# A change to a kernel

A Trainium2 kernel in Tile. Each change is traced through the code before it is run; then its result is given, and at the end why.

## The inputs

From the reference program:

~~~python
kernel_name = 'mk_prb_d1_jaxref_r4_55c6e7'
~~~

The reference program's inputs, by name, type and shape:

~~~text
L0_attn_hidden_states: float32 [4, 2048, 256]
L0_attn_Wq: float32 [256, 256]
L0_attn_Wk: float32 [256, 256]
L0_attn_Wv: float32 [256, 256]
L0_attn_conv_q: float32 [256, 4]
L0_attn_conv_k: float32 [256, 4]
L0_attn_conv_v: float32 [256, 4]
L0_attn_W_init: float32 [1, 16, 16, 16]
L0_attn_ln_gamma: float32 [16]
L0_attn_ln_beta: float32 [16]
L0_attn_Wg: float32 [256, 256]
L0_attn_Wo: float32 [256, 256]
L0_ffn_Wr: float32 [256, 16]
L0_ffn_br: float32 [16]
L0_ffn_W1: float32 [16, 256, 256]
L0_ffn_b1: float32 [16, 256]
L0_ffn_g1: float32 [16, 256]
L0_ffn_be1: float32 [16, 256]
L0_ffn_W2: float32 [16, 256, 256]
L0_ffn_b2: float32 [16, 256]
~~~

## The kernel

This version passes the check below.

~~~python
from contextlib import ExitStack
import concourse.bass as bass
import concourse.tile as tile
from concourse import mybir
from concourse.masks import make_identity
from concourse._compat import with_exitstack
FP = mybir.dt.float32
I32 = mybir.dt.int32
AF = mybir.ActivationFunctionType
ALU = mybir.AluOpType
AX = mybir.AxisListType
PSUM = bass.MemoryType.PSUM
DRAM = bass.MemoryType.DRAM
PE = mybir.EngineType.PE
DVE = mybir.EngineType.DVE
P = 128
LN_EPS = 1e-5
L2_EPS = 1e-12
@with_exitstack
def titans_moe_kernel(
    ctx: ExitStack,
    tc: tile.TileContext,
    x, Wq, Wk, Wv, conv_q, conv_k, conv_v, W_init, ln_gamma, ln_beta, Wg, Wo,
    Wr, br, W1, b1, g1, be1, W2, b2,
    out,
):
    nc = tc.nc
    B, L, D = x.shape
    N = B * L
    H = W_init.shape[1]
    DK = W_init.shape[2]
    E = Wr.shape[1]
    KS = conv_q.shape[1]
    HALO = KS - 1
    BLK = 512
    NB = N // BLK
    BPB = L // BLK
    NC = BLK // P
    NTT = N // P
    HH = H // 2
    NS = (2 * N + E * (P - 1)) // P
    xf = x.rearrange("b l d -> (b l) d")
    of = out.rearrange("b l d -> (b l) d")
    SPLIT = 12
    LANES = 3
    const = ctx.enter_context(tc.tile_pool(name="const", bufs=1))
    keep = ctx.enter_context(tc.tile_pool(name="keep", bufs=1))
    stp = ctx.enter_context(tc.tile_pool(name="stp", bufs=2))
    dram = ctx.enter_context(tc.tile_pool(name="dram", bufs=1, space=DRAM))
    pmm = ctx.enter_context(tc.tile_pool(name="pmm", bufs=6, space=PSUM))
    po = ctx.enter_context(tc.tile_pool(name="po", bufs=1, space=PSUM))
    pst = ctx.enter_context(tc.tile_pool(name="pst", bufs=1, space=PSUM))
    def bank():
        return pmm.tile([P, BLK], FP, name="mm")
    RW = D + 1
    xn_d = dram.tile([N, D], FP, name="xn_d")
    NQ = -(-NS // LANES)
    xs_d = dram.tile([P * NQ * LANES, RW], FP, name="xs_d")
    y_d = dram.tile([2 * N + LANES * P, D], FP, name="y_d")
    res_d = dram.tile([SPLIT * BLK, D], FP, name="res_d")
    XB = 2 * BLK
    LATE = (NB - SPLIT) * XB
    SCR = NB * XB
    WSZ = E * 2 * D
    BIG = max(LATE + 2 * WSZ + E * D, SCR + 10 * XB)
    big = keep.tile([P, BIG], FP, name="big")
    SCRN = BIG - SCR
    assert SPLIT % BPB == 0
    scr = big[:, SCR:]
    TAIL = SCRN - 4 * BLK
    osq, sqq = (
        scr[:, TAIL + z * 2 * BLK : TAIL + (z + 1) * 2 * BLK].rearrange(
            "p (o t) -> p o t", o=2
        )
        for z in range(2)
    )
    def at(off, n):
        return big[:, off : off + n]
    def block_at(i):
        return (i - SPLIT) * XB if i >= SPLIT else LATE + i * XB
    xnT = [at(block_at(i), XB).rearrange("p (a t) -> p a t", a=2) for i in range(NB)]
    w1 = at(LATE, WSZ).rearrange("p (e k) -> p e k", e=E)
    w2 = at(LATE + WSZ, WSZ).rearrange("p (e k) -> p e k", e=E)
    b1b = at(LATE + 2 * WSZ, E * D).rearrange("p (e k) -> p e k", e=E)
    def load_w(w, src, j, n, eng):
        es = slice(j * n, (j + 1) * n)
        eng.dma_start(
            out=w[:, es, :].rearrange("p e (a o) -> p e a o", a=2),
            in_=src[es].rearrange("e (a p) o -> p e a o", p=P),
        )
    def load_b1(j):
        es = bass.ts(j, E // 2)
        nc.sync.dma_start(
            out=b1b[:, es, :].rearrange("p e o -> p (e o)"),
            in_=b1[es].rearrange("e o -> (e o)").partition_broadcast(P),
        )
    ident = const.tile([P, P], FP, name="ident")
    make_identity(nc, ident)
    nhalf = const.tile([P, NC], FP, name="nhalf")
    nc.gpsimd.memset(nhalf, -0.5)
    row_i = const.tile([P, NTT, 2], I32, name="row_i")
    nc.gpsimd.iota(row_i, pattern=[[2 * P, NTT], [1, 2]], base=0, channel_multiplier=2)
    pos_i = const.tile([P, 2, NTT], I32, name="pos_i")
    wts = const.tile([P, 2, NTT], FP, name="wts")
    et_i = const.tile([1, NS], I32, name="et_i")
    g1T = const.tile([P, E, 4], FP, name="g1T")
    wr = const.tile([P, 2, E], FP, name="wr")
    brT = const.tile([E, 1], FP, name="brT")
    wT = {}
    def load_weight(n, w, eng):
        j = len(wT)
        wl = at(block_at(NB - 1 - j // 2) + j % 2 * 2 * D, 2 * D).rearrange(
            "p (o i) -> p o i", o=2
        )
        wT[n] = const.tile([P, 2, D], FP, name=f"w{n}T")
        eng.dma_start(out=wl, in_=w.rearrange("(o p) i -> p o i", p=P))
        return wl
    def turn_weight(n, wl):
        pw = bank()
        for a in range(2):
            for o in range(2):
                nc.tensor.transpose(
                    pw[:, a * D + o * P : a * D + (o + 1) * P],
                    wl[:, o, bass.ts(a, P)], ident,
                )
        nc.scalar.copy(wT[n].rearrange("p a o -> p (a o)"), pw)
    cw = {n: const.tile([P, 2, KS], FP, name=f"c{n}") for n in "kqv"}
    bd = const.tile([P, P], FP, name="bd")
    nc.gpsimd.memset(bd, 1.0)
    bd3 = bd.rearrange("p (h d) -> p h d", d=DK)
    nc.gpsimd.affine_select(
        out=bd3, in_=bd3, pattern=[[-DK, HH], [0, DK]], compare_op=ALU.is_ge,
        fill=0.0, base=0, channel_multiplier=1,
    )
    nc.gpsimd.affine_select(
        out=bd3, in_=bd3, pattern=[[DK, HH], [0, DK]], compare_op=ALU.is_ge,
        fill=0.0, base=DK - 1, channel_multiplier=-1,
    )
    cz = const.tile([P, P], FP, name="cz")
    nc.gpsimd.memset(cz, 1.0)
    nc.gpsimd.affine_select(
        out=cz, in_=cz, pattern=[[1, P]], compare_op=ALU.is_ge,
        fill=0.0, base=0, channel_multiplier=-1,
    )
    ex = const.tile([P, NC, 2, P], FP, name="ex")
    exf = ex.rearrange("p c o q -> p (c o q)")
    nc.gpsimd.memset(exf, 1.0)
    ex3 = exf.rearrange("p (c h d) -> p c h d", c=NC, d=DK)
    nc.gpsimd.affine_select(
        out=ex3, in_=ex3, pattern=[[-32, NC], [-1, H], [0, DK]],
        compare_op=ALU.is_equal, fill=0.0, base=0, channel_multiplier=1,
    )
    tiny = const.tile([P, 1], FP, name="tiny")
    nc.gpsimd.memset(tiny, LN_EPS * L2_EPS)
    tiny2 = const.tile([P, 1], FP, name="tiny2")
    nc.gpsimd.memset(tiny2, L2_EPS)
    s0c = const.tile([P, 2, DK], FP, name="s0c")
    s0 = const.tile([P, 2, P], FP, name="s0")
    gb = const.tile([P, 2], FP, name="gb")
    def load_small():
        for n, w in (("k", conv_k), ("v", conv_v), ("q", conv_q)):
            nc.scalar.dma_start(out=cw[n], in_=w.rearrange("(a p) j -> p a j", p=P))
        nc.scalar.dma_start(
            out=s0c, in_=W_init[0].rearrange("(o h) k v -> (h k) o v", o=2)
        )
        for j, w in enumerate((ln_gamma, ln_beta)):
            for h in range(HH):
                nc.sync.dma_start(
                    out=gb[bass.ts(h, DK), j : j + 1],
                    in_=w.rearrange("(d o) -> d o", o=1),
                )
    hm = const.tile([P, HH], FP, name="hm")
    par = const.tile([P, 2], FP, name="par")
    cen = const.tile([P, P], FP, name="cen")
    hv = const.tile([P, 2, 2, 32], FP, name="hv")
    nc.gpsimd.memset(hv, 0.0)
    NVZ = 2
    vzs = [const.tile([P, 2 * H * 32], FP, name=f"vz{r}") for r in range(NVZ)]
    for t in vzs:
        nc.gpsimd.memset(t, 0.0)
    halo = {n: const.tile([P, 2, HALO], FP, name=f"halo_{n}") for n in "kqv"}
    for t in halo.values():
        nc.gpsimd.memset(t, 0.0)
    czb = cz.unsqueeze(1).to_broadcast([P, 4, P])
    bdb = bd.unsqueeze(1).to_broadcast([P, 2, P])
    def more_constants():
        for n in "kqv":
            nc.vector.tensor_scalar(
                cw[n][:, :, KS - 1], cw[n][:, :, KS - 1], 1.0, None, ALU.add
            )
        nc.vector.tensor_copy(hm, bd3[:, :, 0])
        nc.vector.tensor_reduce(par, hm.rearrange("p (r j) -> p j r", j=2), AX.X, ALU.add)
        nc.vector.scalar_tensor_tensor(cen, bd, -1.0 / DK, ident, ALU.mult, ALU.add)
        for o in range(2):
            for z, f in enumerate((1.0 / DK, LN_EPS)):
                nc.vector.tensor_scalar(
                    hv[:, z, o, bass.ts(o, HH)], hm, f, None, ALU.mult
                )
        s0m = const.tile([P, 2], FP, name="s0m")
        nc.vector.tensor_reduce(s0m, s0c, AX.X, ALU.add)
        nc.vector.scalar_tensor_tensor(
            s0c, s0m.unsqueeze(2).to_broadcast([P, 2, DK]), -1.0 / DK, s0c,
            ALU.mult, ALU.add,
        )
        for o in range(2):
            nc.vector.tensor_tensor(
                s0[:, o, :].rearrange("p (h d) -> p h d", d=DK), bd3,
                s0c[:, o, :].unsqueeze(1).to_broadcast([P, HH, DK]), ALU.mult,
            )
    TE = NTT * E
    logit = scr[:, 0:TE].rearrange("p (t e) -> p t e", e=E)
    XT = NC * D
    assert TE + 4 * XT + 2 * BLK <= SCRN
    def ln_load(i):
        o_ = TE + (i % 2) * 2 * XT
        xt = scr[:, o_ : o_ + XT].rearrange("p (c d) -> p c d", c=NC)
        nc.sync.dma_start(
            out=xt, in_=xf[bass.ts(i, BLK), :].rearrange("(c p) d -> p c d", p=P)
        )
    def ln(i, sp):
        rows = bass.ts(i, BLK)
        o_ = TE + (i % 2) * 2 * XT
        xt = scr[:, o_ : o_ + XT].rearrange("p (c d) -> p c d", c=NC)
        xn = scr[:, o_ + XT : o_ + 2 * XT].rearrange("p (c d) -> p c d", c=NC)
        o_ = TE + 4 * XT + (i % 2) * BLK
        lgT = scr[0:E, o_ : o_ + BLK]
        st = sp.tile([P, NC, 6], FP, name="st")
        mv = sp.tile([P, NC, 2], FP, name="mv")
        for c in range(NC):
            nc.vector.bn_stats(st[:, c, :], xt[:, c, :])
            nc.vector.bn_aggr(mv[:, c, :], st[:, c, :])
        ve = sp.tile([P, NC], FP, name="ve")
        nc.vector.tensor_scalar(ve, mv[:, :, 1], LN_EPS, None, ALU.add)
        rs = sp.tile([P, NC], FP, name="rs")
        nc.gpsimd.tensor_tensor(rs, ve, nhalf, ALU.pow)
        mr = sp.tile([P, NC], FP, name="mr")
        nc.vector.scalar_tensor_tensor(mr, mv[:, :, 0], -1.0, rs, ALU.mult, ALU.mult)
        for c in range(NC):
            nc.scalar.activation(
                xn[:, c, :], xt[:, c, :], AF.Identity,
                bias=mr[:, c : c + 1], scale=rs[:, c : c + 1],
            )
        nc.scalar.dma_start(
            out=xn_d[rows, :].rearrange("(c p) d -> p c d", p=P), in_=xn
        )
        if i + 2 < NB:
            ln_load(i + 2)
        for a in range(2):
            pt = bank()
            for c in range(NC):
                nc.tensor.transpose(
                    pt[:, bass.ts(c, P)], xn[:, c, bass.ts(a, P)], ident
                )
            nc.scalar.copy(xnT[i][:, a, :], pt)
        pl = bank()
        for a in range(2):
            nc.tensor.matmul(
                pl[0:E, :], wr[:, a, :], xnT[i][:, a, :], start=(a == 0), stop=(a == 1)
            )
        nc.scalar.activation(lgT, pl[0:E, :], AF.Identity, bias=brT)
        pt = bank()
        for c in range(NC):
            nc.tensor.transpose(
                pt[:, bass.ts(c, E)], lgT[:, bass.ts(c, P)], ident[:E, :E]
            )
        nc.vector.tensor_copy(
            logit[:, bass.ts(i, NC), :],
            pt[:, 0 : NC * E].rearrange("p (c e) -> p c e", e=E),
        )
    def routing(qp):
        room = {"at": TE, "end": 7 * TE}
        def take(n):
            o_ = room["at"]
            room["at"] += n
            assert room["at"] <= room["end"]
            return scr[:, o_ : o_ + n]
        def big_():
            return take(TE).rearrange("p (t e) -> p t e", e=E)
        t, l2, sa, tot = big_(), big_(), big_(), big_()
        oh = [big_(), big_()]
        room["end"] = TAIL
        def small():
            return take(NTT)
        def over_e(t):
            return t.unsqueeze(2).to_broadcast([P, NTT, E])
        iom = take(E)
        nc.gpsimd.iota(
            iom, pattern=[[1, E]], base=-E, channel_multiplier=0,
            allow_small_or_imprecise_dtypes=True,
        )
        iomb = iom.unsqueeze(1).to_broadcast([P, NTT, E])
        ones = take(P)
        nc.gpsimd.memset(ones, 1.0)
        tri = take(P)
        nc.gpsimd.affine_select(
            out=tri, in_=ones, pattern=[[1, P]], compare_op=ALU.is_gt,
            fill=0.0, base=0, channel_multiplier=-1,
        )
        io64 = take(NTT)
        nc.gpsimd.iota(
            io64, pattern=[[P, NTT]], base=0, channel_multiplier=0,
            allow_small_or_imprecise_dtypes=True,
        )
        ios = take(NS)[0:1, :]
        nc.gpsimd.iota(
            ios, pattern=[[1, NS]], base=0, channel_multiplier=0,
            allow_small_or_imprecise_dtypes=True,
        )
        def first_max(src, k):
            m = small()
            nc.vector.tensor_reduce(m, src, AX.X, ALU.max)
            yield
            nc.vector.tensor_tensor(t, src, over_e(m), ALU.is_equal)
            yield
            nc.vector.tensor_tensor(t, t, iomb, ALU.mult)
            yield
            ix = small()
            nc.vector.tensor_reduce(ix, t, AX.X, ALU.min)
            yield
            nc.vector.tensor_tensor(oh[k], iomb, over_e(ix), ALU.is_equal)
            yield
            return m
        m1 = yield from first_max(logit, 0)
        nc.vector.scalar_tensor_tensor(l2, oh[0], -3.0e38, logit, ALU.mult, ALU.add)
        yield
        m2 = yield from first_max(l2, 1)
        msk = l2
        nc.vector.tensor_tensor(msk, oh[0], oh[1], ALU.add)
        hb = NTT // 2
        for j in range(2):
            pt = bank()
            nc.tensor.matmul(
                pt, ones, msk[:, bass.ts(j, hb), :], start=True, stop=True
            )
            nc.scalar.copy(
                tot[:, bass.ts(j, hb), :], pt.rearrange("p (t e) -> p t e", e=E)
            )
        yield
        def scan(src, n, mk):
            cur, s, r = src, 1, 0
            while s < n:
                nxt = mk(r)
                nc.vector.tensor_copy(nxt[:, 0:s], cur[:, 0:s])
                nc.vector.tensor_tensor(
                    nxt[:, s:n], cur[:, s:n], cur[:, 0 : n - s], ALU.add
                )
                yield
                cur, s, r = nxt, 2 * s, r + 1
            return cur
        inc = yield from scan(tot, NTT, lambda r: (sa, t)[r % 2])
        cnt = take(E)
        nc.vector.tensor_copy(cnt, inc[:, NTT - 1, :])
        pos = sa
        nc.vector.tensor_tensor(pos, inc, tot, ALU.subtract)
        yield
        for j in range(2):
            pt = bank()
            nc.tensor.matmul(pt, tri, msk[:, bass.ts(j, hb), :], start=True, stop=True)
            nc.vector.tensor_tensor(
                pos[:, bass.ts(j, hb), :], pos[:, bass.ts(j, hb), :],
                pt.rearrange("p (t e) -> p t e", e=E), ALU.add,
            )
        yield
        cmpt = tot.rearrange("p t e -> p (t e)").rearrange("p (e t) -> p e t", e=E)
        nc.vector.tensor_tensor(
            cmpt, cnt.unsqueeze(2).to_broadcast([P, E, NTT]),
            io64.unsqueeze(1).to_broadcast([P, E, NTT]), ALU.is_gt,
        )
        yield
        nt = take(E)
        nc.vector.tensor_reduce(nt, cmpt, AX.X, ALU.add)
        yield
        tend = yield from scan(nt, E, lambda r: take(E))
        base = take(E)
        nc.vector.tensor_tensor(base, tend, nt, ALU.subtract)
        nc.vector.tensor_scalar(base, base, float(P), None, ALU.mult)
        nc.vector.tensor_tensor(
            pos, pos, base.unsqueeze(1).to_broadcast([P, NTT, E]), ALU.add
        )
        yield
        posf = take(2 * NTT).rearrange("p (k t) -> p k t", k=2)
        for k in range(2):
            nc.vector.tensor_tensor(t, pos, oh[k], ALU.mult)
            yield
            nc.vector.tensor_reduce(posf[:, k, :], t, AX.X, ALU.add)
            yield
        nc.vector.tensor_copy(pos_i, posf)
        yield
        room["at"], room["end"] = 2 * TE, 5 * TE
        nc.vector.tensor_tensor(t, logit, over_e(m1), ALU.subtract)
        nc.scalar.activation(t, t, AF.Exp)
        e2 = small()
        nc.vector.tensor_tensor(e2, m2, m1, ALU.subtract)
        nc.scalar.activation(e2, e2, AF.Exp)
        yield
        sm = small()
        nc.vector.tensor_reduce(sm, t, AX.X, ALU.add)
        yield
        p1 = small()
        nc.vector.reciprocal(p1, sm)
        p2 = small()
        nc.vector.tensor_tensor(p2, e2, p1, ALU.mult)
        den = small()
        nc.vector.tensor_tensor(den, p1, p2, ALU.add)
        nc.vector.tensor_scalar(den, den, 1e-9, None, ALU.max)
        rden = small()
        nc.vector.reciprocal(rden, den)
        nc.vector.tensor_tensor(wts[:, 0, :], p1, rden, ALU.mult)
        nc.vector.tensor_tensor(wts[:, 1, :], p2, rden, ALU.mult)
        yield
        le = take(NS * E)[0:1, :].rearrange("p (s e) -> p s e", e=E)
        nc.vector.tensor_tensor(
            le, ios.unsqueeze(2).to_broadcast([1, NS, E]),
            tend[0:1, :].unsqueeze(1).to_broadcast([1, NS, E]), ALU.is_ge,
        )
        yield
        et = take(NS)[0:1, :]
        nc.vector.tensor_reduce(et, le, AX.X, ALU.add)
        nc.vector.tensor_scalar(et_i, et, float(E - 1), None, ALU.min)
        yield
    def name(ins):
        return ins.ins if isinstance(ins, bass.BassInstruction) else ins
    def wait_for(ins, others):
        for o in others:
            tc.add_manual_dep(
                name(ins), o.name,
                mybir.DependencyInfo(
                    mybir.DependencyClass.Sync, mybir.DependencyReason.DATA
                ),
                reason="rows of several scatters",
            )
    def scatter_rows(done, dst, index, src):
        ins = nc.gpsimd.indirect_dma_start(
            out=dst[:, :],
            out_offset=bass.IndirectOffsetOnAxis(ap=index, axis=0),
            in_=src,
            in_offset=None,
        )
        tc.keep_in_program_order(ins)
        ins = name(ins)
        for j, o in enumerate(reversed(done)):
            if j != LANES - 1:
                tc.declare_no_dep(ins, o, reason="no two write the same row")
        if len(done) >= LANES:
            wait_for(ins, done[-LANES:][:1])
        done.append(ins)
    xs_done, y_done = [], []
    NXT = 7
    xt2 = [
        at(LATE + 3 * WSZ // 2 + j * 2 * RW, 2 * RW).rearrange("p (k w) -> p k w", k=2)
        for j in range(NXT)
    ]
    assert NXT * 2 * RW <= WSZ // 2 and LANES * RW <= XB
    empty = at(LATE, LANES * RW).rearrange("p (q w) -> p q w", q=LANES)
    def load_rows(g):
        t = xt2[g % NXT]
        nc.sync.dma_start(
            out=t[:, :, 0:D],
            in_=xn_d[bass.ts(g, P), :].unsqueeze(1).to_broadcast([P, 2, D]),
        )
    def scatter():
        for g in range(NXT):
            load_rows(g)
        for g in range(NTT):
            t = xt2[g % NXT]
            nc.gpsimd.tensor_copy(
                t[:, :, D : D + 1].bitcast(I32), row_i[:, g, :].unsqueeze(2)
            )
            for k in range(2):
                scatter_rows(xs_done, xs_d, pos_i[:, k, g : g + 1], t[:, k, :])
                if k == 1 and g + NXT < NTT:
                    load_rows(g + NXT)
                yield
    def empty_row():
        nc.gpsimd.memset(empty, 0.0)
        nc.gpsimd.iota(
            empty[:, :, D : D + 1].bitcast(I32), pattern=[[P, LANES], [1, 1]],
            base=2 * N, channel_multiplier=1,
        )
    A = {}
    G = {}
    state = {}
    todo = {"ln": 2, "route": None, "scatter": None}
    def tick():
        if todo["scatter"] is not None:
            if next(todo["scatter"], "end") == "end":
                todo["scatter"] = None
    def tick_behind(ins):
        if todo["scatter"] is not None:
            n = len(xs_done)
            tick()
            if len(xs_done) > n:
                wait_for(xs_done[-1], [name(ins)])
    def over_d(t, n):
        return t.unsqueeze(2).to_broadcast([P, n, DK])
    def values(t):
        return t.rearrange("p (a s d) -> p a s d", s=4, d=DK)[:, :, 0:4:3, :]
    def project(i, n, bp):
        a_ = A.setdefault(i, {})
        zT = bp.tile([P, 2, BLK], FP, name=f"{n}T", bufs=1 if n == "v" else 2)
        a_[n] = zT
        for o in range(2):
            pp = bank()
            for a in range(2):
                nc.tensor.matmul(
                    pp, wT[n][:, a, bass.ts(o, P)], xnT[i][:, a, :],
                    start=(a == 0), stop=(a == 1),
                )
            raw = bp.tile([P, HALO + BLK], FP, name="raw")
            nc.scalar.copy(raw[:, 0:HALO], halo[n][:, o, :])
            nc.scalar.copy(raw[:, HALO:], pp)
            if i % BPB < BPB - 1:
                nc.scalar.copy(halo[n][:, o, :], pp[:, BLK - HALO :])
            else:
                nc.gpsimd.memset(halo[n][:, o, :], 0.0)
            acc = bp.tile([P, BLK], FP, name="acc")
            nc.scalar.activation(
                acc, pp, AF.Copy, scale=cw[n][:, o, KS - 1 : KS]
            )
            for j in range(KS - 1):
                nc.vector.scalar_tensor_tensor(
                    acc, raw[:, j : j + BLK], cw[n][:, o, j : j + 1], acc,
                    ALU.mult, ALU.add,
                )
            nc.scalar.activation(zT[:, o, :], acc, AF.Silu)
            tick()
    def keys(i, bp):
        a_ = A[i]
        kt = bp.tile([P, NC, D], FP, name="kt")
        ss = bp.tile([P, NC, H], FP, name="ss", bufs=1)
        for u in range(2):
            pt = bank()
            for c in range(2):
                for o in range(2):
                    nc.tensor.transpose(
                        pt[:, c * D + o * P : c * D + (o + 1) * P],
                        a_["k"][:, o, bass.ts(2 * u + c, P)], ident,
                    )
            nc.scalar.copy(kt[:, 2 * u : 2 * u + 2, :].rearrange("p c d -> p (c d)"), pt)
            sq = bp.tile([P, BLK], FP, name="sqk", bufs=1)
            nc.scalar.activation(sq, pt, AF.Square)
            nc.vector.tensor_reduce(
                ss[:, 2 * u : 2 * u + 2, :].rearrange("p c h -> p (c h)"),
                sq.rearrange("p (h d) -> p h d", d=DK), AX.X, ALU.add,
            )
        a_["kt"], a_["ss"] = kt, ss
    def keys_root(i, bp):
        ss = A[i]["ss"]
        nc.scalar.activation(ss, ss, AF.Sqrt, bias=tiny2)
    def keys_rest(i, bp):
        rn = bp.tile([P, NC, H], FP, name="rn")
        nc.vector.reciprocal(rn, A[i]["ss"])
        A[i]["rn"] = rn
    def vals(i, u):
        a_ = A[i]
        a_.setdefault("vz", [])
        pt = bank()
        for c in range(2):
            for o in range(2):
                nc.tensor.matmul(
                    pt[:, c * D + o * P : c * D + (o + 1) * P],
                    a_["v"][:, o, bass.ts(2 * u + c, P)], cen,
                    start=True, stop=True,
                )
        vz = vzs[(2 * i + u) % NVZ]
        rn = a_["rn"][:, 2 * u : 2 * u + 2, :].rearrange("p c h -> p (c h)")
        nc.vector.tensor_tensor(
            values(vz),
            pt.rearrange("p (a s d) -> p a s d", s=2, d=DK),
            over_d(rn, 2 * H).rearrange("p (a s) d -> p a s d", s=2),
            ALU.mult,
        )
        for c in range(2):
            a_["vz"].append(vz[:, c * H * 32 : (c + 1) * H * 32])
    def mask_q(g, cp):
        i, c = divmod(g, NC)
        qm = cp.tile([P, 2, 2, P], FP, name="qm")
        nc.gpsimd.tensor_tensor(
            qm, A[i]["q"][:, :, bass.ts(c, P)].unsqueeze(2).to_broadcast([P, 2, 2, P]),
            par.unsqueeze(1).unsqueeze(3).to_broadcast([P, 2, 2, P]), ALU.mult,
        )
        A[i].setdefault("qm", {})[c] = qm
        if c % 2 == 0:
            tick()
    def scores(g, cp):
        i, c = divmod(g, NC)
        a_, cols = A[i], bass.ts(c, P)
        qm = a_["qm"].pop(c)
        ps = [bank() for r in range(4)]
        for o in range(2):
            for r in range(4):
                rows = bass.ts(r, 32)
                nc.tensor.matmul(
                    ps[r][:, bass.ts(o, 2 * P)], a_["k"][rows, o, cols], qm[rows, o, :, :],
                    start=True, stop=True,
                )
        sm = []
        for r in range(4):
            s = cp.tile([P, 2, 2, P], FP, name="sm", bufs=8)
            ins = nc.vector.tensor_tensor(
                s.rearrange("p o j q -> p (o j) q"),
                ps[r].rearrange("p (z q) -> p z q", q=P), czb, ALU.mult,
            )
            sm.append(s)
            if r % 2 == 0:
                tick_behind(ins)
        G[g] = sm
    def mix(g, bp, cp):
        i, c = divmod(g, NC)
        a_, cols, sm = A[i], bass.ts(c, P), G.pop(g)
        in_seq = g % (BPB * NC)
        vz = a_["vz"][c]
        if in_seq == 0:
            state["p"] = pst.tile([P, 2, P], FP, name="st")
            state["s"] = s0
        pu = state["p"]
        if c % 2 == 0:
            a_["pso"] = po.tile([P, 2, 2, P], FP, name="pso")
        pso = a_["pso"]
        for o in range(2):
            nc.tensor.matmul(
                pso[:, o, c % 2, :], state["s"][:, o, :], a_["q"][:, o, cols],
                start=(c % 2 == 0 and o == 0), stop=False, skip_group_check=True,
            )
        for o in range(2):
            for j in range(2):
                for r in range(4):
                    h = o * HH + 2 * r + j
                    nc.tensor.matmul(
                        pso[bass.ts(r, 32), o, c % 2, :], vz[:, bass.ts(h, 32)],
                        sm[r][:, o, j, :],
                        start=False, stop=(j == 1), skip_group_check=True,
                    )
        if in_seq == 0:
            for o in range(2):
                nc.tensor.matmul(
                    pu[:, o, :], ident, s0[:, o, :],
                    start=(o == 0), stop=False, skip_group_check=True,
                )
        if in_seq < BPB * NC - 1:
            for o in range(2):
                nc.tensor.matmul(
                    pu[:, o, :], a_["kt"][:, c, bass.ts(o, P)],
                    values(vz)[:, bass.ts(o, 4)],
                    start=False, stop=True, skip_group_check=True,
                )
            s2 = stp.tile([P, 2, P], FP, name="s")
            ins = nc.vector.tensor_tensor(s2, pu, bdb, ALU.mult)
            state["s"] = s2
            tick_behind(ins)
        if c == 0:
            a_["oc"] = bp.tile([P, 2, BLK], FP, name="oc", bufs=2)
        if c % 2 == 1:
            to = slice((c - 1) * P, (c + 1) * P)
            src = pso.rearrange("p o c q -> p o (c q)")
            nc.scalar.copy(a_["oc"][:, :, to], src)
            nc.scalar.activation(osq[:, :, to], src, AF.Square)
    def q_squares(i):
        for o in range(2):
            nc.scalar.activation(sqq[:, o, :], A[i]["q"][:, o, :], AF.Square)
    def sums(i, cs):
        pv = bank()
        for z, t in enumerate((osq, sqq)):
            for o in range(2):
                for c in cs:
                    nc.tensor.matmul(
                        pv[bass.ts(c, 32), 0:P], hv[:, z, o, :], t[:, o, bass.ts(c, P)],
                        start=(z == 0 and o == 0), stop=(z == 1 and o == 1),
                        skip_group_check=True,
                    )
        A[i]["pv"] = pv
    def sums_root(i, cs, bp):
        a_ = A[i]
        rows = slice(cs[0] * 32, (cs[-1] + 1) * 32)
        if "sd" not in a_:
            a_["sd"] = bp.tile([P, P], FP, name="sd", bufs=1)
        nc.scalar.activation(
            a_["sd"][rows, :], a_["pv"][rows, 0:P], AF.Sqrt, bias=tiny[rows, :]
        )
    def norm_root(i, cs):
        rows = slice(cs[0] * 32, (cs[-1] + 1) * 32)
        rs = A[i]["sd"]
        nc.vector.reciprocal(rs[rows, :], rs[rows, :])
    def norm_out(i, cs):
        a_ = A[i]
        rows = slice(cs[0] * 32, (cs[-1] + 1) * 32)
        to = slice(cs[0] * P, (cs[-1] + 1) * P)
        n = len(cs) * P
        rs = a_["sd"]
        oc = a_["oc"]
        for o in range(2):
            pb = bank()
            for z, c in enumerate(cs):
                nc.tensor.matmul(
                    pb[:, bass.ts(z, P)], ex[rows, c, o, :], rs[rows, :],
                    start=True, stop=True,
                )
            nc.vector.scalar_tensor_tensor(
                oc[:, o, to], oc[:, o, to], gb[:, 0:1], pb[:, 0:n], ALU.mult, ALU.mult
            )
        for o in range(2):
            pg = bank()
            for a in range(2):
                nc.tensor.matmul(
                    pg[:, 0:n], wT["g"][:, a, bass.ts(o, P)], xnT[i][:, a, to],
                    start=(a == 0), stop=(a == 1),
                )
            nc.vector.scalar_tensor_tensor(
                oc[:, o, to], oc[:, o, to], gb[:, 1:2], pg[:, 0:n], ALU.add, ALU.mult
            )
    def rows2(t, u):
        return t[bass.ts(u, 2 * P), :].rearrange("(c p) d -> p c d", p=P)
    def y_at(u):
        j = u % 3 if u < SPLIT * NC // 2 else 3 + u % 3
        return at(SCR + j * 4 * D, 4 * D).rearrange("p (z d) -> p z d", z=4)
    def r_at(u):
        return at(SCR + 24 * D + u % 3 * 2 * D, 2 * D).rearrange("p (c d) -> p c d", c=2)
    assert 30 * D <= TAIL
    def gather(u):
        ins = nc.sync.dma_start(
            out=y_at(u).rearrange("p (c k) d -> p c k d", k=2),
            in_=y_d[u * 4 * P : (u + 1) * 4 * P, :].rearrange(
                "(c p k) d -> p c k d", p=P, k=2
            ),
        )
        wait_for(ins, y_done[-LANES:])
    def experts_out(u, r, behind):
        y = y_at(u)
        for z in range(4):
            c, k = divmod(z, 2)
            w = wts[:, k, 2 * u + c : 2 * u + c + 1]
            if behind:
                nc.scalar.activation(y[:, z, :], y[:, z, :], AF.Copy, scale=w)
            else:
                nc.vector.scalar_tensor_tensor(
                    r[:, c, :], y[:, z, :], w, r[:, c, :], ALU.mult, ALU.add
                )
        if behind:
            yk = y.rearrange("p (c k) d -> p c k d", k=2)
            for k in range(2):
                nc.gpsimd.tensor_tensor(r, r, yk[:, :, k, :], ALU.add)
        nc.sync.dma_start(out=rows2(of, u), in_=r)
    def ahead(u, cp):
        xr = cp.tile([P, 2, D], FP, name="xr")
        nc.sync.dma_start(out=xr, in_=rows2(xf, u))
        if 2 * u >= SPLIT * NC:
            gather(u)
        A[2 * u // NC].setdefault("xr", {})[u] = xr
    def project_out(u):
        i, c = divmod(2 * u, NC)
        a_ = A[i]
        xr = a_["xr"].pop(u)
        py = bank()
        for c_ in range(2):
            for o in range(2):
                nc.tensor.matmul(
                    py[:, bass.ts(c_, D)], a_["oc"][:, o, bass.ts(c + c_, P)],
                    wT["o"][:, o, :], start=(o == 0), stop=(o == 1),
                )
        nc.vector.tensor_tensor(xr, py.rearrange("p (c d) -> p c d", c=2), xr, ALU.add)
        if i < SPLIT:
            nc.sync.dma_start(out=rows2(res_d, u), in_=xr)
        else:
            experts_out(u, xr, False)
        if c == NC - 2:
            del A[i]
    def finish_early():
        n = SPLIT * NC // 2
        for u in range(n + 2):
            if u < n:
                gather(u)
                nc.sync.dma_start(out=r_at(u), in_=rows2(res_d, u))
            if u >= 2:
                experts_out(u - 2, r_at(u - 2), True)
            yield
    def attention(first, last, bp, cp, beside):
        every = list(range(NC))
        project(first, "k", bp)
        beside(-4)
        keys(first, bp)
        keys_root(first, bp)
        keys_rest(first, bp)
        project(first, "v", bp)
        beside(-3)
        project(first, "q", bp)
        vals(first, 0)
        beside(-2)
        mask_q(first * NC, cp)
        project(first + 1, "k", bp)
        beside(-1)
        for st in range((last - first) * NC):
            g = first * NC + st
            i, c = divmod(g, NC)
            prev, more, more2 = i > first, i + 1 < last, i + 2 < last
            if c < NC - 1:
                mask_q(g + 1, cp)
            scores(g, cp)
            if st >= 1:
                mix(g - 1, bp, cp)
            if c == 0:
                vals(i, 1)
                if more:
                    project(i + 1, "v", bp)
            elif c == 1:
                if more:
                    keys(i + 1, bp)
                if prev:
                    sums(i - 1, every)
                if more:
                    project(i + 1, "q", bp)
                    keys_root(i + 1, bp)
                if prev:
                    sums_root(i - 1, every, bp)
                    norm_root(i - 1, every)
                if more:
                    keys_rest(i + 1, bp)
            elif c == 2:
                if more:
                    vals(i + 1, 0)
                if prev:
                    for j in range(NC // 2):
                        ahead((i - 1) * NC // 2 + j, cp)
                    norm_out(i - 1, every)
            else:
                if more:
                    mask_q(g + 1, cp)
                if more2:
                    project(i + 2, "k", bp)
                if prev:
                    for j in range(NC // 2):
                        project_out((i - 1) * NC // 2 + j)
                q_squares(i)
            beside(st)
        i = last - 1
        for cs in (every[:2], every[2:]):
            u = (i * NC + cs[0]) // 2
            ahead(u, cp)
            if cs[0] > 0:
                mix(last * NC - 1, bp, cp)
            sums(i, cs)
            sums_root(i, cs, bp)
            norm_root(i, cs)
            norm_out(i, cs)
            project_out(u)
        beside((last - first) * NC)
    with ExitStack() as ph:
        bp = ph.enter_context(tc.tile_pool(name="bp", bufs=2))
        cp = ph.enter_context(tc.tile_pool(name="cp", bufs=2))
        sp = ph.enter_context(tc.tile_pool(name="sp", bufs=2))
        qp = ph.enter_context(tc.tile_pool(name="qp", bufs=1))
        ln_load(0)
        nc.scalar.dma_start(out=wr, in_=Wr.rearrange("(a p) e -> p a e", p=P))
        nc.scalar.dma_start(out=brT, in_=br.rearrange("(e o) -> e o", o=1))
        wk = load_weight("k", Wk, nc.scalar)
        ln_load(1)
        wv = load_weight("v", Wv, nc.scalar)
        load_small()
        wq, wg, wo = (
            load_weight(n, w, nc.sync) for n, w in (("q", Wq), ("g", Wg), ("o", Wo))
        )
        ln(0, sp)
        turn_weight("k", wk)
        more_constants()
        ln(1, sp)
        turn_weight("v", wv)
        for n, w in (("q", wq), ("g", wg), ("o", wo)):
            turn_weight(n, w)
        def beside(st):
            if st == 4 * NC - 1:
                load_w(w1, W1, 0, E // 4, nc.sync)
            for j in range(1, 4):
                if st == (2 * j + 2) * NC + 2:
                    load_w(w1, W1, j, E // 4, nc.sync)
            if st == 10 * NC + 2:
                load_w(w2, W2, 0, E // 4, nc.sync)
            if todo["ln"] < NB:
                for _ in range(2):
                    ln(todo["ln"], sp)
                    todo["ln"] += 1
                return
            if todo["route"] is None:
                todo["route"] = routing(qp)
            if st == NC + 2:
                empty_row()
            elif NC + 2 < st <= NC + 10:
                t0, t1 = (j * NQ // 8 for j in (st - NC - 3, st - NC - 2))
                for q in range(LANES):
                    nc.scalar.dma_start(
                        out=xs_d.rearrange("(t q p) w -> p q t w", q=LANES, p=P)[
                            :, q, t0:t1, :
                        ],
                        in_=empty[:, q, :].unsqueeze(1).to_broadcast([P, t1 - t0, RW]),
                    )
            if todo["route"] != "done":
                for _ in range(4):
                    if next(todo["route"], "end") == "end":
                        todo["route"] = "done"
                        load_b1(0)
                        load_b1(1)
                        break
            elif st >= NC + 10 and not xs_done and todo["scatter"] is None:
                todo["scatter"] = scatter()
        attention(0, SPLIT, bp, cp, beside)
        while todo["scatter"] is not None:
            tick()
    with ExitStack() as ph:
        wp = ph.enter_context(tc.tile_pool(name="wp", bufs=1, reuse_waits="tile"))
        mp = ph.enter_context(tc.tile_pool(name="mp", bufs=3, reuse_waits="tile"))
        b2b = wp.tile([P, E, D], FP, name="b2b")
        nc.scalar.dma_start(
            out=b2b.rearrange("p e o -> p (e o)"),
            in_=b2.rearrange("e o -> (e o)").partition_broadcast(P),
        )
        for j in range(1, 4):
            load_w(w2, W2, j, E // 4, nc.scalar)
        gl = wp.tile([E, 2, D], FP, name="gl")
        nc.sync.dma_start(out=gl[:, 0, :], in_=g1)
        nc.sync.dma_start(out=gl[:, 1, :], in_=be1)
        pg = bank()
        for j in range(2):
            for a in range(2):
                nc.tensor.transpose(
                    pg[:, bass.ts(2 * j + a, E)], gl[:, j, bass.ts(a, P)], ident[:E, :E]
                )
        nc.vector.tensor_copy(
            g1T.rearrange("p e j -> p j e"),
            pg[:, 0 : 4 * E].rearrange("p (j e) -> p j e", e=E),
        )
        M = {}
        def fetch(t):
            xg = mp.tile([P, RW], FP, name="xg", bufs=10)
            ins = nc.sync.dma_start(out=xg, in_=xs_d[bass.ts(t, P), :])
            wait_for(ins, xs_done[-LANES:])
            M[t] = {"xg": xg}
        def spare(t):
            pool, name = ((po, "pso"), (pst, "st"))[t % 2]
            return pool.tile([P, D], FP, name=f"pt{t % 2}", tag=name)
        def turn(t):
            d_ = M[t]
            pt = spare(t)
            for a in range(2):
                nc.tensor.transpose(pt[:, bass.ts(a, P)], d_["xg"][:, bass.ts(a, P)], ident)
            xT = mp.tile([P, 2, P], FP, name="xTs")
            nc.scalar.copy(xT.rearrange("p a t -> p (a t)"), pt[:, 0:D])
            d_["xT"] = xT
        def up(t):
            d_ = M[t]
            d_["e_pe"], d_["e_v"] = (
                nc.values_load(
                    et_i[0:1, t : t + 1], engines=(eng,), min_val=0, max_val=E - 1,
                    skip_runtime_bounds_check_because="clamped to the experts",
                )
                for eng in (PE, DVE)
            )
            e_v = d_["e_v"]
            pu = bank()
            for a in range(2):
                nc.tensor.matmul(
                    pu[:, 0:D], d_["xT"][:, a, :],
                    w1[:, bass.ds(d_["e_pe"], 1), bass.ts(a, D)].rearrange(
                        "p e o -> p (e o)"
                    ),
                    start=(a == 0), stop=(a == 1),
                )
            hs = mp.tile([P, D], FP, name="hs")
            nc.vector.tensor_tensor(
                hs, pu[:, 0:D],
                b1b[:, bass.ds(e_v, 1), :].rearrange("p e o -> p (e o)"), ALU.add,
            )
            st = mp.tile([P, 6], FP, name="hst")
            nc.vector.bn_stats(st, hs)
            mv = mp.tile([P, 2], FP, name="hmv")
            nc.vector.bn_aggr(mv, st)
            ve = mp.tile([P, 1], FP, name="hve")
            nc.vector.tensor_scalar(ve, mv[:, 1:2], LN_EPS, None, ALU.add)
            rs = mp.tile([P, 1], FP, name="hrs")
            nc.gpsimd.tensor_tensor(rs, ve, nhalf[:, 0:1], ALU.pow)
            gt = mp.tile([P, 4], FP, name="gt", bufs=6)
            nc.vector.tensor_copy(
                gt, g1T[:, bass.ds(e_v, 1), :].rearrange("p e j -> p (e j)")
            )
            d_.update(hs=hs, mv=mv, rs=rs, gt=gt)
        def norm(t):
            d_ = M[t]
            hn = mp.tile([P, D], FP, name="hn")
            nc.vector.tensor_scalar(
                hn, d_["hs"], d_["mv"][:, 0:1], d_["rs"], ALU.subtract, ALU.mult
            )
            d_["hn"] = hn
        def bend(t):
            d_ = M[t]
            pt = bank()
            for a in range(2):
                nc.tensor.transpose(pt[:, bass.ts(a, P)], d_["hn"][:, bass.ts(a, P)], ident)
            hT = mp.tile([P, 2, P], FP, name="hTs")
            for a in range(2):
                nc.scalar.activation(
                    hT[:, a, :], pt[:, bass.ts(a, P)], AF.Gelu,
                    bias=d_["gt"][:, 2 + a : 3 + a], scale=d_["gt"][:, a : a + 1],
                )
            d_["hT"] = hT
        def down(t):
            d_ = M.pop(t)
            pd = bank()
            for a in range(2):
                nc.tensor.matmul(
                    pd[:, 0:D], d_["hT"][:, a, :],
                    w2[:, bass.ds(d_["e_pe"], 1), bass.ts(a, D)].rearrange(
                        "p e o -> p (e o)"
                    ),
                    start=(a == 0), stop=(a == 1),
                )
            ys = mp.tile([P, D], FP, name="ys", bufs=5)
            nc.vector.tensor_tensor(
                ys, pd[:, 0:D],
                b2b[:, bass.ds(d_["e_v"], 1), :].rearrange("p e o -> p (e o)"), ALU.add,
            )
            scatter_rows(y_done, y_d, d_["xg"][:, D : D + 1].bitcast(I32), ys)
        with tc.manual_schedule(engines={PE, DVE, mybir.EngineType.Activation}):
            for t in range(-4, NS + 3):
                for part, lag in (
                    (fetch, -4), (turn, -1), (up, 0), (norm, 1), (bend, 2), (down, 3),
                ):
                    if 0 <= t - lag < NS:
                        part(t - lag)
    with ExitStack() as ph:
        bp = ph.enter_context(tc.tile_pool(name="bp2", bufs=2, reuse_waits="tile"))
        cp = ph.enter_context(tc.tile_pool(name="cp2", bufs=2, reuse_waits="tile"))
        early = finish_early()
        def beside2(st):
            for _ in range(1 if st % 2 else 2):
                next(early, None)
        attention(SPLIT, NB, bp, cp, beside2)
        for _ in early:
            pass
_INS = [
    "L0_attn_hidden_states", "L0_attn_Wq", "L0_attn_Wk", "L0_attn_Wv",
    "L0_attn_conv_q", "L0_attn_conv_k", "L0_attn_conv_v", "L0_attn_W_init",
    "L0_attn_ln_gamma", "L0_attn_ln_beta", "L0_attn_Wg", "L0_attn_Wo",
    "L0_ffn_Wr", "L0_ffn_br", "L0_ffn_W1", "L0_ffn_b1", "L0_ffn_g1",
    "L0_ffn_be1", "L0_ffn_W2", "L0_ffn_b2",
]
_OUTS = [((4, 2048, 256), "float32")]
def kernel(**inputs):
    import numpy as _np
    import concourse.bacc as _bacc
    import concourse.tile as _tile
    from concourse import mybir as _mybir
    from concourse.bass_utils import run_bass_kernel_spmd as _run
    nc = _bacc.Bacc("TRN2", target_bir_lowering=False, num_devices=1)
    arrays, args = {}, []
    for name in _INS:
        a = _np.ascontiguousarray(inputs[name])
        arrays[f"in_{name}_dram"] = a
        args.append(nc.dram_tensor(f"in_{name}_dram", a.shape, _mybir.dt.from_np(a.dtype), kind="ExternalInput").ap())
    for i, (shape, dtype) in enumerate(_OUTS):
        dt = _mybir.dt.from_np(_np.dtype(dtype))
        args.append(nc.dram_tensor(f"out_{i}_dram", shape, dt, kind="ExternalOutput").ap())
    with _tile.TileContext(nc) as tc:
        titans_moe_kernel(tc, *args)
    r = _run(nc, [arrays], core_ids=[0])
    got = tuple(r.results[0][f"out_{i}_dram"] for i in range(len(_OUTS)))
    return got[0]
~~~

## The check

Each version is built for the chip and then run in the instruction-level simulator with its race detector on. The run must end, and the outputs must be finite and agree with the reference within bounds. A version can fail by a data race, a semaphore race, a deadlock, NaN or inf, wrong values, a read of memory that it has not written, or a refusal by the build. The simulator fills memory that was never written with NaN and refuses most reads of bytes that still belong to an earlier tile. Tile gives a tile its slot at its first write; tiles of one tag take their slots in the order in which the code first writes them, while other ready work may be reordered; a deadlock over slots is found when the kernel is built. The race detector takes semaphore waits and drains, with what follows from them, as order. Queue order serves between TensorE's matmuls and transposes, except in the row-tile case below; on another engine it does not order a compute instruction's write after an earlier compute instruction's read, whatever the distance. It also counts as data races, when nothing orders them, two engines on one PSUM bank and 32-partition quadrant, reads included; two matmuls from different row tiles of one tiling mode into one bank and quadrant; and two Pool instructions in which different Q7 cores both read or both write the same 16 partitions, the cores being counted from each operand's start partition. A wait on an engine's compute instruction covers its earlier compute instructions. Most reads of SBUF or PSUM bytes last written under another tensor's name are refused, padding included.

## Change 1, to the kernel above

~~~diff
--- before.py
+++ after.py
@@ -874,9 +874,8 @@
             if st == 10 * NC + 2:
                 load_w(w2, W2, 0, E // 4, nc.sync)
             if todo["ln"] < NB:
-                for _ in range(2):
-                    ln(todo["ln"], sp)
-                    todo["ln"] += 1
+                ln(todo["ln"], sp)
+                todo["ln"] += 1
                 return
             if todo["route"] is None:
                 todo["route"] = routing(qp)
@@ -892,7 +891,7 @@
                         in_=empty[:, q, :].unsqueeze(1).to_broadcast([P, t1 - t0, RW]),
                     )
             if todo["route"] != "done":
-                for _ in range(4):
+                for _ in range(5):
                     if next(todo["route"], "end") == "end":
                         todo["route"] = "done"
                         load_b1(0)
~~~

### Trace

1. Hunk 1, in `beside`: each call made while `todo["ln"] < NB` now runs one `ln` instead of two, then returns. It touches `xnT`, the `ln` region of `scr`, the `sp` and `mm` tags, and whatever code follows the `return`. Hunk 2: the routing generator advances five steps per call instead of four. No shape or semaphore is edited.

2. Constants. N = 8192, NB = 16, NC = 4, NTT = 64. The routing banks give 32·E = 512, so E = 16. NS = (16384 + 2032)//128 = 143, NQ = 48, RW = 257, XB = 1024, LATE = 4·1024 = 4096, SCR = 16384.

3. Trips of `beside` by hand. `todo["ln"]` starts at 2. Old: st −4 runs 2 and 3, and so on, until st 2 runs 14 and 15; st 3 is the first call past the `return`. New: st −4 runs 2, st −1 runs 5, st 0 runs 6, st 6 runs 12, st 9 runs 15. The first call past the `return` is st 10.

4. Do the projections still get `xnT` in time? `project(i + 2, "k", bp)` is issued at st 4i + 3. At st 3 it needs block 2, written at st −4. At st 7 it needs block 3, written at st −3. By st 39 it needs block 11, written at st 5. Writers precede readers throughout, and `ln_load(i + 2)` still runs once per block with two alternating buffers. This place closes.

5. Which tests on `st` lie after the `return`? `if st == NC + 2: empty_row()` is st 6, `elif NC + 2 < st <= NC + 10` is st 7 to 14, and the `elif st >= NC + 10` that creates the scatter is st 14 or later. At st 6, `todo["ln"]` is 12, below 16, so the call runs `ln(12)` and returns. `empty_row()` is called nowhere else, so it is never executed.

6. The fill of `xs_d` is cut too. Step j = st − 7 fills t from 6j to 6j + 6, over three lanes. st 7, 8 and 9 return early, so j = 0, 1, 2 are lost: t 0 to 17, which is row tiles 0 to 53. st 10 to 14 still issue j = 3 to 7, tiles 54 to 143.

7. What do those later fills carry? `empty = at(LATE, LANES * RW)` is 771 columns from 4096, inside `xnT[0]` (`block_at(0)` is LATE). Those bytes were written by `ln(0)` under the same tile `big`, so the read itself is allowed. But the rows are now activations, and column D, meant to be an int32 row from 2N upward, holds float bits.

8. Does the scatter cover the lost rows? `scatter_rows(xs_done, xs_d, pos_i...)` writes 128·128 = 16384 token rows at expert bases rounded up to 128. Experts start on tile boundaries, so the last tile of an expert holds padding unless its count is a multiple of 128. Tiles 0 to 53 hold about six experts at roughly 1024 rows each; all of them coming out as exact multiples is not credible. Those padding rows have no writer at all.

9. Who reads them? `fetch(t)` copies all 128 rows, `in_=xs_d[bass.ts(t, P), :]`, for every t below 143. For a partial tile near t = 8 the padding rows were never written, so the simulator holds NaN there. `down` then takes `d_["xg"][:, D : D + 1].bitcast(I32)` as row offsets into `y_d`, which has 16384 + 384 = 16768 rows. NaN bits, or the float bits of step 7, make an offset far beyond that. `turn` would also put the NaN rows through the TensorE transpose before then.

10. Hunk 2. Routing yields: 5 + 1 + 5 + 1 + 6 + 1 + 1 + 1 + 1 + 4 + 1 + 4 + 1 + 1 + 1 + 1 + 1 + 1 = 37. Five per call from st 10 ends at st 17, and the scatter is created at st 18. Its 128 steps are drained by `while todo["scatter"] is not None: tick()`. `load_b1` writes scr columns 4096 to 8191 after `ln` and routing used them, under Tile's tracked dependencies. Nothing fails here.

11. Slots and order: the `sp` tags keep the same sequence with less crowding, and the loss of the memset and iota only removes writers. No cycle appears.

12. Weighing. The certain fault is the lost `empty_row()` and the lost first three fills. It is met when `fetch` reads unwritten rows of `xs_d`, and again as an out-of-range scatter index. NaN reported on the way through `turn` is the nearest alternative label. The forecast is a read of never-written memory or an out-of-bounds access.

Verdict before the run: it reads memory that it has not written, or goes out of bounds (chance of passing: 2 in 100).

### Result

The version produced NaN or inf.

~~~text
NonfiniteError: xs_d_76 has 7967 nan elements, 24.21875%
~~~

## Trying a fix

Steps 5, 6, 8 and 9 found this fault. A row tile of `xs_d` holds 128·257 = 32896 elements; 7967 is 31·257, or 24.21875%. So 31 whole padding rows are unwritten: the early `return` skipped `empty_row()` and three fills.

~~~diff
--- before.py
+++ after.py
@@ -874,10 +874,4 @@
             if st == 10 * NC + 2:
                 load_w(w2, W2, 0, E // 4, nc.sync)
-            if todo["ln"] < NB:
-                ln(todo["ln"], sp)
-                todo["ln"] += 1
-                return
-            if todo["route"] is None:
-                todo["route"] = routing(qp)
             if st == NC + 2:
                 empty_row()
@@ -891,4 +885,10 @@
                         in_=empty[:, q, :].unsqueeze(1).to_broadcast([P, t1 - t0, RW]),
                     )
+            if todo["ln"] < NB:
+                ln(todo["ln"], sp)
+                todo["ln"] += 1
+                return
+            if todo["route"] is None:
+                todo["route"] = routing(qp)
             if todo["route"] != "done":
                 for _ in range(5):
~~~

`empty_row()` runs at st 6, after `norm_out(0)` last reads `xnT[0]`; all eight fills run at st 7 to 14, before `load_w` overwrites `empty` at st 15. The pace of `ln` and routing stays. Scatters start after st 18 and are drained before the experts. No tile or space is added; blocks 12 to 15 lie outside `empty`. The remaining risk is a scheduling fault hidden by the NaN. Chance of passing: 90 in 100.

The patched version passed the check.

The run confirms that the code cut off by the early `return` was the fault: the NaN rows are those of the lost fills, and the lost `empty_row()` was not tested alone. The patched version was not run on a chip. The patch cures it: `empty_row()` and the fills no longer depend on the pace of `ln`. Both hunks' paces stay, and no part of the change is given up. The run does not prove the five-step routing hunk alone, since both hunks ran together.

## Why change 1 failed

The deciding rule comes from the code and the check: every row that `fetch` reads needs a writer, and unwritten memory holds NaN. Before the change the early `return` stopped at st 2, ahead of the first test that it could skip.

A chip would be harmed (not run): column D of those rows supplies the row index for the scatter into `y_d`, and would be whatever bytes lay in DRAM.

The trace in hindsight. The trace had the cause right. Its forecast named the read of unwritten memory, and the check reported that as NaN. Steps 5, 6, 8 and 9 decided the case.

Step 12 had NaN as its alternative label, but placed it "on the way through `turn`". The message names `xs_d`, with a share that fits one fetched tile, so the NaN was caught at the read in `fetch`, before `turn`.

Step 8's "roughly 1024 rows each" and step 9's "near t = 8" were estimates that no run tested. The bad scatter index was not reached. Step 7's second fault, fills from an uncleared `empty`, is absent from the patched version, where `empty_row()` runs at st 6. The counts in steps 3, 6 and 10 hold.

Step 10 is loose in giving the drain to the `while` alone: ticks inside `attention` come first, and the `while` takes what is left, if anything.

To carry over. When work per call is reduced in a function that returns early, list every test on the step number below that `return` and check that each such step is still reached. An exact-match test that is skipped once loses its work altogether.
